# A change to a kernel

A Trainium2 kernel in Tile for eight cores. Each change is traced through the code before it is run; then its result is given, and at the end why.

## The inputs

From the reference program:

~~~python
kernel_name = 'mk_seq_preln_d1_jaxref_r4_1837bf'
_drawn_inputs = setup_float32
def setup_float32(seed: int=0):
    np.random.seed(seed)
    _w = jnp.asarray
    def _L0_attn_setup():
        import jax, jax.numpy as jnp
        import numpy as np
        MAX_WAVELENGTH = 10000.0
        NEG_INF = -1000000000.0
        def apply_rope(x):
            S, D = (x.shape[1], x.shape[-1])
            inv_freq = 1.0 / MAX_WAVELENGTH ** (jnp.arange(0, D, 2, dtype=jnp.float32) / D)
            t = jnp.arange(S, dtype=jnp.float32)[:, None] * inv_freq[None, :]
            emb = jnp.concatenate([t, t], axis=-1)
            cos = jnp.cos(emb)[None, :, None, :].astype(x.dtype)
            sin = jnp.sin(emb)[None, :, None, :].astype(x.dtype)
            x1, x2 = jnp.split(x, 2, axis=-1)
            rotated = jnp.concatenate([-x2, x1], axis=-1)
            return x * cos + rotated * sin
        key = jax.random.key(0)
        k1, k2, k3 = jax.random.split(key, 3)
        B, S, dim = (2, 512, 256)
        x = jax.random.normal(k1, (B, S, dim), dtype=jnp.float32)
        w_qkv = jax.random.normal(k2, (dim, 3 * dim), dtype=jnp.float32) * dim ** (-0.5)
        w_proj = jax.random.normal(k3, (dim, dim), dtype=jnp.float32) * dim ** (-0.5)
        b_proj = jnp.zeros((dim,), dtype=jnp.float32)
        return {'x': x, 'w_qkv': w_qkv, 'w_proj': w_proj, 'b_proj': b_proj}
    _L0_attn_in = _L0_attn_setup()
    def _L0_ffn_setup():
        import jax, jax.numpy as jnp
        import numpy as np
        INPUT_SIZE = 256
        OUTPUT_SIZE = 256
        key = jax.random.key(0)
        kx, kt, kp, ktn, kpn = jax.random.split(key, 5)
        x = jax.random.normal(kx, (8, 512, INPUT_SIZE), dtype=jnp.float32)
        theta = jax.random.normal(kt, (INPUT_SIZE, OUTPUT_SIZE), dtype=jnp.float32) * 0.02
        phi = jax.random.normal(kp, (INPUT_SIZE, OUTPUT_SIZE), dtype=jnp.float32) * 0.02
        theta_noise = jax.random.normal(ktn, (INPUT_SIZE, OUTPUT_SIZE), dtype=jnp.float32) * 0.01
        phi_noise = jax.random.normal(kpn, (INPUT_SIZE, OUTPUT_SIZE), dtype=jnp.float32) * 0.01
        return {'x': x, 'theta': theta, 'phi': phi, 'theta_noise': theta_noise, 'phi_noise': phi_noise}
    _L0_ffn_in = _L0_ffn_setup()
    _d = {'L0_attn_x': _L0_attn_in['x'], 'L0_attn_w_qkv': _L0_attn_in['w_qkv'], 'L0_attn_w_proj': _L0_attn_in['w_proj'], 'L0_attn_b_proj': _L0_attn_in['b_proj'], 'L0_ffn_theta': _L0_ffn_in['theta'], 'L0_ffn_phi': _L0_ffn_in['phi'], 'L0_ffn_theta_noise': _L0_ffn_in['theta_noise'], 'L0_ffn_phi_noise': _L0_ffn_in['phi_noise']}
    _x0 = _d['L0_attn_x']
    _d['L0_attn_x'] = jax.random.normal(jax.random.fold_in(jax.random.key(0), 1), (4, 2048, 256), dtype=_x0.dtype)
    del _x0
    return _d
def setup_float32(seed=0):
    import zlib
    import numpy as np
    out = dict(_drawn_inputs(seed))
    spreads = {'L0_attn_b_proj': (0.0, 0.1)}
    factors = {'L0_ffn_theta': 8.0, 'L0_ffn_theta_noise': 8.0}
    for name, (base, spread) in spreads.items():
        noise = np.random.default_rng([zlib.crc32(name.encode()), seed]).standard_normal(out[name].shape)
        drawn = base * np.exp(spread * noise) if base else spread * noise
        out[name] = jnp.asarray(drawn.astype(out[name].dtype))
    for name, factor in factors.items():
        out[name] = (out[name] * factor).astype(out[name].dtype)
    return out
def setup_inputs():
    return {k: jnp.asarray(v).astype(jnp.bfloat16) for k, v in setup_float32(0).items()}
~~~

## The kernel

This version passes the check below. Lines that stand in the diff are not repeated here, as marked.

~~~python
# ... lines 1 to 3 stand in the diff
from concourse.replica_groups import get_cc_xor_peer_info
FP32 = mybir.dt.float32
BF16 = mybir.dt.bfloat16
I32 = mybir.dt.int32
ACT = mybir.ActivationFunctionType
ALU = mybir.AluOpType
ENG = mybir.EngineType
S = 2048
D = 256
H = 16
HD = 16
NCH = 4
MAGIC = 12582912.0
TWO_PI = 6.283185307179586
def input_shard_spec():
    return {"L0_attn_x": (("core_a", "core_b"), None, None)}
def _tables():
    import ml_dtypes
    bf = ml_dtypes.bfloat16
    inv = 1.0 / 10000.0 ** (np.arange(0, HD, 2, dtype=np.float64) / HD)
    ang = np.arange(S, dtype=np.float64)[None, :] * np.concatenate([inv, inv])[:, None]
    ext = np.tile(np.concatenate([np.cos(ang), np.sin(ang)], 0), (4, 1)).astype(bf)
    own = np.stack([ext[:, p::2] for p in range(2)])
    k = np.arange(128)[:, None]
# ... lines 28 to 36 stand in the diff
    wqkv = ins["L0_attn_w_qkv"]
# ... lines 38 to 68 stand in the diff
            w = 4 // n
            for i in range(n):
                nc.sync.dma_start(
                    out=xs[c][:, i * w : i * w + w, :], in_=xv[:, 4 * c + i * w : 4 * c + i * w + w, :]
                )
        def load_rope(c):
            nc.sync.dma_start(out=rope[c][:], in_=rope_d[:, c * 512 : c * 512 + 512])
            nc.sync.dma_start(
# ... lines 77 to 88 stand in the diff
        nc.sync.dma_start(out=mask[:], in_=mask_d[bass.ds(par, 1), :, :].rearrange("q p n -> (q p) n"))
# ... lines 90 to 100 stand in the diff
            nc.vector.tensor_copy(wext[:, kt, :, 0:16], wv)
            nc.vector.tensor_copy(wext[:, kt, :, 24:32], wv[:, :, 0:8])
            nc.vector.tensor_scalar(wext[:, kt, :, 16:24], wv[:, :, 8:16], -1.0, None, ALU.mult)
        def wx(kind, kt, g):
            return wext[:, kt, 16 * kind + 4 * g : 16 * kind + 4 * g + 4, :].rearrange("p h d -> p (h d)")
# ... lines 106 to 123 stand in the diff
                out=wp_sb[32 * h : 32 * h + 16, :, :],
# ... lines 125 to 154 stand in the diff
                nc.vector.bn_stats(st[:, i, :], src(i))
# ... lines 156 to 241 stand in the diff
            steps = []
            for jp in range(2 * c):
                steps.append([(2 * jp, 256, 0), (2 * jp + 1, 256, 256)])
            steps.append([(4 * c, 256, 0), (4 * c + 1, 192, 256), (4 * c + 3, 64, 448)])
            steps.append([(4 * c + 2, 128, 0)])
# ... lines 247 to 258 stand in the diff
                                nc.tensor.matmul(
                                    sp[:, hh, col : col + w],
                                    lhsT=kx[kb // 4][r0 : r0 + 32, g, (kb % 4) * 128 : (kb % 4) * 128 + 128],
                                    rhs=qx[c][r0 : r0 + 32, g, 256 - w : 256],
                                    start=True,
                                    stop=True,
                                    tile_position=(r0, 0),
# ... lines 266 to 404 stand in the diff
~~~

## The check

Each version is built for the chip and then run in the instruction-level simulator with its race detector on. The run must end, and the outputs must be finite and agree with the reference within bounds. A version can fail by a data race, a semaphore race, a deadlock, NaN or inf, wrong values, a read of memory that it has not written, or a refusal by the build. The simulator fills memory that was never written with NaN and refuses most reads of bytes that still belong to an earlier tile. Tile gives a tile its slot at its first write; tiles of one tag take their slots in the order in which the code first writes them, while other ready work may be reordered; a deadlock over slots is found when the kernel is built.

## Change 1, to the kernel above

~~~diff
--- before.py
+++ after.py
@@ -1,3 +1,4 @@
+from contextlib import ExitStack
 import numpy as np
 import concourse.bass as bass
 from concourse import mybir
@@ -28,9 +29,16 @@
     j = np.arange(64)[None, :]
     mask = np.stack([2 * j + p >= k for p in range(2)]).astype(bf)
     eye16 = np.eye(16)
-    ssum = np.kron(np.eye(4), np.block([[eye16, eye16], [eye16, eye16]])).astype(bf)
-    ident = np.eye(128).astype(bf)
-    return ext, own, mask, ssum, ident
+    ssum = np.kron(np.eye(4), np.block([[eye16, eye16], [eye16, eye16]]))
+    gat = np.zeros((128, 4, 128))
+    bc = np.zeros((128, 4, 128))
+    for g in range(4):
+        for h in range(4):
+            gat[32 * h + 16, g, 32 * g + 8 * h : 32 * g + 8 * h + 8] = 1
+            bc[32 * g + 8 * h, g, 32 * h : 32 * h + 32] = 1
+    early = np.concatenate([np.eye(128), ssum], 1).astype(bf)
+    late = np.concatenate([gat.reshape(128, 512), bc.reshape(128, 512)], 1).astype(bf)
+    return ext, own, mask, early, late
 def kernel(tc, ins, outs):
     nc = tc.nc
     x = ins["L0_attn_x"]
@@ -38,31 +46,39 @@
     wproj = ins["L0_attn_w_proj"]
     bproj = ins["L0_attn_b_proj"]
     out = outs[0]
-    rope_np, own_np, mask_np, ssum_np, ident_np = _tables()
+    rope_np, own_np, mask_np, early_np, late_np = _tables()
     rope_d = nc.inline_tensor(rope_np, name="rope_tab")
     own_d = nc.inline_tensor(own_np, name="own_tab")
     mask_d = nc.inline_tensor(mask_np, name="mask_tab")
-    ssum_d = nc.inline_tensor(ssum_np, name="ssum_tab")
-    ident_d = nc.inline_tensor(ident_np, name="ident_tab")
+    early_d = nc.inline_tensor(early_np, name="early_tab")
+    late_d = nc.inline_tensor(late_np, name="late_tab")
     with (
         tc.sbuf_pool(name="const", bufs=1) as cst,
         tc.sbuf_pool(name="work", bufs=2) as wk,
-        tc.sbuf_pool(name="pt", bufs=8) as ptp,
+        tc.sbuf_pool(name="pt", bufs=10) as ptp,
         tc.psum_pool(name="spool", bufs=3) as sps,
         tc.psum_pool(name="accp", bufs=2) as accps,
+        tc.psum_pool(name="bgp", bufs=1) as bgps,
+        ExitStack() as stack,
     ):
-        nc.scalar.preload_act_table_set("trig_and_small")
         xs = [cst.tile([128, 4, D], BF16, name=f"xs{c}") for c in range(NCH)]
         rope = [cst.tile([128, 512], BF16, name=f"rope{c}") for c in range(NCH)]
         ropeq = [cst.tile([128, 256], BF16, name=f"ropeq{c}") for c in range(NCH)]
-        ident = cst.tile([128, 128], BF16, name="ident")
-        ssum = cst.tile([128, 128], BF16, name="ssum")
+        early_sb = cst.tile([128, 256], BF16, name="early_sb")
+        late_sb = cst.tile([128, 1024], BF16, name="late_sb")
+        ident, ssum = early_sb[:, 0:128], early_sb[:, 128:256]
+        gat = lambda g: late_sb[:, g * 128 : g * 128 + 128]
+        bcm = lambda g: late_sb[:, 512 + g * 128 : 640 + g * 128]
         mask = cst.tile([128, 64], BF16, name="mask")
         w_sb = cst.tile([128, 2, 3 * D], BF16, name="w_sb")
         wp_sb = cst.tile([128, 4, D], BF16, name="wp_sb")
         b_sb = cst.tile([128, D], BF16, name="b_sb")
         th = cst.tile([128, 4, 2, D], BF16, name="th")
         xown = cst.tile([128, 8, D], BF16, name="xown")
+        zero = cst.tile([128, 512], BF16, name="zero")
+        nc.vector.memset(zero[:], 0.0)
+        mhalf = cst.tile([128, 4], FP32, name="mhalf")
+        nc.vector.memset(mhalf[:], -0.5)
         xv = x.rearrange("o (t r) d -> r (o t) d", r=128)
         xo = x.rearrange("o (t r q) d -> (o q) r t d", q=2, r=128)
         def load_x(c, n=1):
@@ -77,12 +93,17 @@
                 out=ropeq[c][:],
                 in_=own_d[bass.ds(par, 1), :, c * 256 : c * 256 + 256].rearrange("q p n -> (q p) n"),
             )
+        def load_x0(eng, i):
+            eng.dma_start(out=xs[0][:, 2 * i : 2 * i + 2, :], in_=xv[:, 2 * i : 2 * i + 2, :])
+        load_x0(nc.sync, 0)
+        load_x0(nc.scalar, 1)
+        wv3 = wqkv.rearrange("(k p) n -> p k n", p=128)
+        nc.sync.dma_start(out=w_sb[:, :, 0:512], in_=wv3[:, :, 0:512])
+        nc.scalar.dma_start(out=early_sb[:], in_=early_d[:])
+        nc.scalar.dma_start(out=w_sb[:, :, 512:768], in_=wv3[:, :, 512:768])
+        nc.scalar.preload_act_table_set("trig_and_small")
         for i, nm in enumerate(["L0_ffn_theta", "L0_ffn_theta_noise", "L0_ffn_phi", "L0_ffn_phi_noise"]):
             nc.gpsimd.dma_start(out=th[:, i, :, :], in_=ins[nm].rearrange("(k p) n -> p k n", p=128))
-        load_x(0, 2)
-        nc.scalar.dma_start(out=w_sb[:], in_=wqkv.rearrange("(k p) n -> p k n", p=128))
-        nc.scalar.dma_start(out=ident[:], in_=ident_d[:])
-        nc.scalar.dma_start(out=ssum[:], in_=ssum_d[:])
         par = nc.sync.partition_id() % 2
         parpe = nc.tensor.partition_id() % 2
         load_rope(0)
@@ -90,11 +111,12 @@
         for c in range(1, NCH):
             load_x(c)
             load_rope(c)
+            if c == 1:
+                nc.sync.dma_start(out=late_sb[:], in_=late_d[:])
         nc.sync.dma_start(out=xown[:], in_=xo[bass.ds(par, 1), :, :, :].rearrange("q r t d -> (q r) t d"))
-        epsb = cst.tile([128, 1], FP32, name="epsb")
-        nc.gpsimd.memset(epsb[:], 1e-5)
-        ones32 = cst.tile([128, 32], BF16, name="ones32")
-        nc.gpsimd.memset(ones32[:], 1.0)
+        warm = sps.tile([128, 2, 512], FP32, name="s")
+        for i in range(10):
+            nc.tensor.matmul(warm[:, i % 2, :], lhsT=zero[:, 0:128], rhs=zero[:], start=True, stop=True)
         wext = cst.tile([128, 2, 32, 32], BF16, name="wext")
         for kt in range(2):
             wv = w_sb[:, kt, 0:512].rearrange("p (h d) -> p h d", d=16)
@@ -106,18 +128,19 @@
         cs = cst.tile([128, 2, 2, D], BF16, name="cs")
         tf = wk.tile([128, 2, 2, D], FP32, name="tf", bufs=1)
         tn = wk.tile([128, 2, 2, D], FP32, name="tn", bufs=1)
-        for k in range(2):
-            nc.gpsimd.tensor_add(tf[:, k], th[:, 2 * k], th[:, 2 * k + 1])
-            nc.scalar.activation(tn[:, k], tf[:, k], ACT.Copy, bias=MAGIC, scale=1.0 / TWO_PI)
-            nc.scalar.activation(tn[:, k], tn[:, k], ACT.Copy, bias=-MAGIC)
-            nc.gpsimd.tensor_scalar(tn[:, k], tn[:, k], -TWO_PI, None, ALU.mult)
-            nc.gpsimd.tensor_add(tf[:, k], tf[:, k], tn[:, k])
-            if k == 0:
-                nc.scalar.activation(tn[:, k], tf[:, k], ACT.Sin, scale=0.5)
-                nc.scalar.activation(cs[:, :, k, :], tn[:, k], ACT.Square, scale=2.0**0.5)
-            else:
-                sin_last = nc.scalar.activation(cs[:, :, k, :], tf[:, k], ACT.Sin)
-        nc.scalar.preload_act_table_set("natural_log_exp_and_others")
+        def ffn_weights():
+            for k in range(2):
+                nc.gpsimd.tensor_add(tf[:, k], th[:, 2 * k], th[:, 2 * k + 1])
+                nc.scalar.activation(tn[:, k], tf[:, k], ACT.Copy, bias=MAGIC, scale=1.0 / TWO_PI)
+                nc.scalar.activation(tn[:, k], tn[:, k], ACT.Copy, bias=-MAGIC)
+                nc.gpsimd.tensor_scalar(tn[:, k], tn[:, k], -TWO_PI, None, ALU.mult)
+                nc.gpsimd.tensor_add(tf[:, k], tf[:, k], tn[:, k])
+                if k == 0:
+                    nc.scalar.activation(tn[:, k], tf[:, k], ACT.Sin, scale=0.5)
+                    nc.scalar.activation(cs[:, :, k, :], tn[:, k], ACT.Square, scale=2.0**0.5)
+                else:
+                    sin_last = nc.scalar.activation(cs[:, :, k, :], tf[:, k], ACT.Sin)
+            nc.scalar.preload_act_table_set("natural_log_exp_and_others")
         nc.gpsimd.memset(wp_sb[:], 0.0)
         for h in range(4):
             nc.gpsimd.dma_start(
@@ -125,30 +148,15 @@
                 in_=wproj.rearrange("(g h d) n -> h d g n", g=4, h=4)[h],
             )
         nc.gpsimd.dma_start(out=b_sb[:], in_=bproj.rearrange("(o n) -> o n", o=1).partition_broadcast(128))
+        def xb_init():
+            nc.gpsimd.tensor_tensor(xb[:], xown[:], b_sb[:].unsqueeze(1).broadcast_to([128, 8, D]), ALU.add)
         xnT = [cst.tile([128, 2, 512], BF16, name=f"xnT{c}") for c in range(NCH)]
         kx = [cst.tile([128, 4, 512], BF16, name=f"kx{c}") for c in range(NCH)]
         qx = [cst.tile([128, 4, 256], BF16, name=f"qx{c}") for c in range(NCH)]
         vx = [cst.tile([128, 4, H, 32], BF16, name=f"vx{c}") for c in range(NCH)]
         xb = cst.tile([128, 8, D], FP32, name="xb")
         rbuf = cst.tile([128, 4, 8, 2, D], BF16, name="rbuf")
-        nc.gpsimd.memset(rbuf[:], 0.0)
-        def rsqrt_newton(v, n, tag):
-            y = wk.tile([128, n], FP32, name=f"ny{tag}")
-            a = wk.tile([128, n], FP32, name=f"na{tag}")
-            h = wk.tile([128, n], FP32, name=f"nh{tag}")
-            nc.vector.tensor_scalar(h[:], v, -0.5, None, ALU.mult)
-            nc.vector.tensor_scalar(
-                y[:].bitcast(I32), v.bitcast(I32), 1, None, ALU.logical_shift_right
-            )
-            nc.vector.tensor_scalar(
-                y[:].bitcast(I32), y[:].bitcast(I32), -1.0, float(0x5F3759DF), ALU.mult, ALU.add
-            )
-            for _ in range(3):
-                nc.vector.tensor_mul(a[:], y[:], y[:])
-                nc.vector.tensor_mul(a[:], a[:], h[:])
-                nc.vector.scalar_tensor_tensor(y[:], a[:], 1.5, y[:], ALU.add, ALU.mult)
-            return y
-        def layernorm(src, dst, n, tag, newton):
+        def layernorm(src, dst, n, tag):
             st = wk.tile([128, n, 6], FP32, name=f"st{tag}")
             mv = wk.tile([128, n, 2], FP32, name=f"mv{tag}")
             for i in range(n):
@@ -156,86 +164,97 @@
             for i in range(n):
                 nc.vector.bn_aggr(mv[:, i, :], st[:, i, :])
             rs = wk.tile([128, n], FP32, name=f"rs{tag}")
-            if newton:
-                nc.vector.tensor_scalar(rs[:], mv[:, :, 1], 1e-5, None, ALU.add)
-                rs = rsqrt_newton(rs[:], n, tag)
-            else:
-                nc.scalar.activation(rs[:], mv[:, :, 1], ACT.Ln, bias=epsb[:, 0:1])
-                nc.scalar.activation(rs[:], rs[:], ACT.Exp, scale=-0.5)
+            nc.gpsimd.tensor_scalar(rs[:], mv[:, :, 1], 1e-5, None, ALU.add)
+            nc.gpsimd.tensor_tensor(rs[:], rs[:], mhalf[:, 0:n], ALU.pow)
             for i in range(n):
                 nc.vector.tensor_scalar(
                     dst(i), src(i), mv[:, i, 0:1], rs[:, i : i + 1], ALU.subtract, ALU.mult
                 )
-        def bank2():
-            return sps.tile([128, 2, 512], FP32, name="s")
+        def sbank(dt=FP32):
+            return sps.tile([128, 2, 512] if dt == FP32 else [128, 2, 1024], dt, name="s")
+        def bank(early, dt=FP32):
+            if early:
+                return sbank(dt)[:, 0, :]
+            return bgps.tile([128, 512] if dt == FP32 else [128, 1024], dt, name="bg")[:]
         def prep_tasks(c, early):
             xn = wk.tile([128, 4, D], BF16, name="xn")
             qe = wk.tile([128, 4, 256], BF16, name="qe")
             def ln():
-                nc.gpsimd.memset(vx[c][:], 0.0)
-                layernorm(lambda i: xs[c][:, i, :], lambda i: xn[:, i, :], 4, "a", early)
+                layernorm(lambda i: xs[c][:, i, :], lambda i: xn[:, i, :], 4, "a")
+            def vinit():
+                nc.gpsimd.memset(vx[c][:, :, :, 17:32], 0.0)
+                nc.gpsimd.memset(vx[c][:, :, :, 16:17], 1.0)
             def tr():
-                tp = sps.tile([128, 2, 4, 128], BF16, name="s")
+                tp = bank(early, BF16).rearrange("p (a t n) -> p a t n", a=2, t=4)
                 for dt in range(2):
                     for t in range(4):
-                        nc.tensor.transpose(tp[:, dt, t, :], xn[:, t, dt * 128 : dt * 128 + 128], ident[:])
-                nc.vector.tensor_copy(xnT[c][:].rearrange("p a n -> p (a n)"), tp[:].rearrange("p a t n -> p (a t n)"))
-            def k(gp):
-                kp = bank2()
+                        nc.tensor.transpose(tp[:, dt, t, :], xn[:, t, dt * 128 : dt * 128 + 128], ident)
+                nc.vector.tensor_copy(xnT[c][:].rearrange("p a n -> p (a n)"), tp.rearrange("p a t n -> p (a t n)"))
+            def k(g):
+                kp = bank(early)
+                for dt in range(2):
+                    nc.tensor.matmul(kp, lhsT=wx(1, dt, g), rhs=xnT[c][:, dt, :], start=dt == 0, stop=dt == 1)
+                nc.vector.tensor_mul(kx[c][:, g, :], kp, rope[c][:])
+            def q1(gp):
+                qp = bank(early)
                 for j in range(2):
                     for dt in range(2):
                         nc.tensor.matmul(
-                            kp[:, j, :], lhsT=wx(1, dt, 2 * gp + j), rhs=xnT[c][:, dt, :], start=dt == 0, stop=dt == 1
-                        )
-                nc.vector.tensor_mul(
-                    kx[c][:, 2 * gp : 2 * gp + 2, :], kp[:], rope[c][:].unsqueeze(1).broadcast_to([128, 2, 512])
-                )
-            def q1():
-                qp = bank2()
-                for g in range(4):
-                    for dt in range(2):
-                        nc.tensor.matmul(
-                            qp[:, g // 2, (g % 2) * 256 : (g % 2) * 256 + 256],
-                            lhsT=wx(0, dt, g),
+                            qp[:, j * 256 : j * 256 + 256],
+                            lhsT=wx(0, dt, 2 * gp + j),
                             rhs=xnT[c][:, dt, :].rearrange("p (j q) -> p q j", q=2)[:, bass.ds(parpe, 1), :],
                             start=dt == 0,
                             stop=dt == 1,
                         )
                 nc.vector.tensor_mul(
-                    qe[:],
-                    qp[:].rearrange("p a (b n) -> p (a b) n", b=2),
-                    ropeq[c][:].unsqueeze(1).broadcast_to([128, 4, 256]),
-                )
-            def q2():
-                qs = bank2()
-                for a in range(2):
-                    nc.tensor.matmul(
-                        qs[:, a, :],
-                        lhsT=ssum[:],
-                        rhs=qe[:, 2 * a : 2 * a + 2, :].rearrange("p g n -> p (g n)"),
-                        start=True,
-                        stop=True,
-                    )
-                dst, src = qx[c][:].rearrange("p g n -> p (g n)"), qs[:].rearrange("p a n -> p (a n)")
+                    qe[:, 2 * gp : 2 * gp + 2, :],
+                    qp.rearrange("p (b n) -> p b n", b=2),
+                    ropeq[c][:].unsqueeze(1).broadcast_to([128, 2, 256]),
+                )
+            def q2(gp):
+                qs = bank(early)
+                nc.tensor.matmul(
+                    qs,
+                    lhsT=ssum,
+                    rhs=qe[:, 2 * gp : 2 * gp + 2, :].rearrange("p g n -> p (g n)"),
+                    start=True,
+                    stop=True,
+                )
+                dst = qx[c][:, 2 * gp : 2 * gp + 2, :].rearrange("p g n -> p (g n)")
                 if c == 0:
-                    nc.scalar.copy(dst, src)
+                    nc.scalar.copy(dst, qs)
                 else:
-                    nc.vector.tensor_copy(dst, src)
-            def v():
-                vp = bank2()
-                for t in range(4):
+                    nc.vector.tensor_copy(dst, qs)
+            def v(tp):
+                vp = bank(early)
+                for t in range(2):
                     for dt in range(2):
                         nc.tensor.matmul(
-                            vp[:, t // 2, (t % 2) * 256 : (t % 2) * 256 + 256],
-                            lhsT=xnT[c][:, dt, t * 128 : t * 128 + 128],
+                            vp[:, t * 256 : t * 256 + 256],
+                            lhsT=xnT[c][:, dt, (2 * tp + t) * 128 : (2 * tp + t) * 128 + 128],
                             rhs=w_sb[:, dt, 512:768],
                             start=dt == 0,
                             stop=dt == 1,
                         )
                 nc.vector.tensor_copy(
-                    vx[c][:, :, :, 0:16], vp[:].rearrange("p a (b h d) -> p (a b) h d", b=2, d=16)
-                )
-            return [ln, tr, q1, lambda: k(0), q2, v, lambda: k(1)]
+                    vx[c][:, 2 * tp : 2 * tp + 2, :, 0:16], vp.rearrange("p (b h d) -> p b h d", b=2, d=16)
+                )
+            L = lambda f, *a: lambda: f(*a)
+            return [
+                ln,
+                L(lambda: (tr(), vinit())),
+                L(q1, 0),
+                L(k, 0),
+                L(q2, 0),
+                L(v, 0),
+                L(v, 1),
+                L(k, 1),
+                L(q1, 1),
+                L(q2, 1),
+                L(k, 2),
+                L(k, 3),
+            ]
+        ob = {}
         on = {}
         def attn_steps(c, g):
             st = {}
@@ -247,12 +266,15 @@
             nseg = sum(len(s) for s in steps)
             res = []
             seen = 0
+            meng = nc.gpsimd if c < 2 else nc.vector
+            if g == 0:
+                ob[c] = wk.tile([128, 4, 256], BF16, name="ob")
             for step in steps:
                 width = step[-1][2] + step[-1][1]
                 pts = []
                 def score(step=step, width=width, pts=pts):
                     for hp in range(2):
-                        sp = bank2()
+                        sp = sbank()
                         for kb, w, col in step:
                             for hh in range(2):
                                 r0 = 32 * (2 * hp + hh)
@@ -266,139 +288,186 @@
                                 )
                         pt = ptp.tile([128, 2, 512], BF16, name="pt")
                         nc.scalar.activation(pt[:, :, 0:width], sp[:, :, 0:width], ACT.Exp, scale=0.25)
-                        for kb, w, col in step:
-                            if kb >= 4 * c:
-                                nc.vector.tensor_mul(
-                                    pt[:, :, col : col + 64],
-                                    pt[:, :, col : col + 64],
-                                    mask[:].unsqueeze(1).broadcast_to([128, 2, 64]),
-                                )
+                        if step[0][0] == 4 * c:
+                            p2 = pt[:].rearrange("p h (s n) -> p h s n", s=2)[:, :, :, 0:64]
+                            meng.tensor_tensor(
+                                p2, p2, mask[:].unsqueeze(1).unsqueeze(1).broadcast_to([128, 2, 2, 64]), ALU.mult
+                            )
+                            p1 = pt[:, :, 448:512]
+                            meng.tensor_tensor(p1, p1, mask[:].unsqueeze(1).broadcast_to([128, 2, 64]), ALU.mult)
+                        elif step[0][0] == 4 * c + 2:
+                            p1 = pt[:, :, 0:64]
+                            meng.tensor_tensor(p1, p1, mask[:].unsqueeze(1).broadcast_to([128, 2, 64]), ALU.mult)
                         pts.append(pt)
                 def value(step=step, pts=pts, seen=seen):
                     if seen == 0:
-                        st["acc"] = accps.tile([128, 2, 256], FP32, name="acc")
+                        st["acc"] = accps.tile([128, 256], FP32, name="acc")
                     acc = st["acc"]
                     for i, (kb, w, col) in enumerate(step):
-                        first, last = seen + i == 0, seen + i == nseg - 1
-                        for part in range(2):
-                            for h in range(4):
-                                nc.tensor.matmul(
-                                    acc[32 * h : 32 * h + 32, part, 256 - w : 256],
-                                    lhsT=vx[kb // 4][:, kb % 4, 4 * g + h, :] if part == 0 else ones32[:],
-                                    rhs=pts[h // 2][:, h % 2, col : col + w],
-                                    start=first and part == 0,
-                                    stop=last,
-                                    tile_position=(0, 32 * h),
-                                    skip_group_check=True,
-                                )
+                        for h in range(4):
+                            nc.tensor.matmul(
+                                acc[32 * h : 32 * h + 32, 256 - w : 256],
+                                lhsT=vx[kb // 4][:, kb % 4, 4 * g + h, :],
+                                rhs=pts[h // 2][:, h % 2, col : col + w],
+                                start=seen + i == 0,
+                                stop=seen + i == nseg - 1,
+                                tile_position=(0, 32 * h),
+                                skip_group_check=True,
+                            )
                     if seen + len(step) == nseg:
-                        rec = wk.tile([128, 256], FP32, name="rec")
-                        nc.vector.reciprocal(rec[:], acc[:, 1, :])
-                        o = wk.tile([128, 256], BF16, name="on", bufs=8)
-                        nc.vector.tensor_mul(o[:], acc[:, 0, :], rec[:])
-                        on[c, g] = o
+                        nc.vector.tensor_copy(ob[c][:, g, :], acc[:])
                 res.append((score, value))
                 seen += len(step)
             return res
+        def norm(c, gs):
+            if gs[0] == 0:
+                on[c] = wk.tile([128, 4, 256], BF16, name="on")
+            st = {}
+            def n1():
+                lp = bank(False)
+                for g in gs:
+                    nc.tensor.matmul(
+                        lp[:, 0:256], lhsT=gat(g), rhs=ob[c][:, g, :], start=g == gs[0], stop=g == gs[-1]
+                    )
+                lo, hi = 32 * gs[0], 32 * gs[-1] + 32
+                st["rec"] = rec = wk.tile([128, 256], BF16, name="rec")
+                if len(gs) < 4:
+                    nc.gpsimd.memset(rec[:], 0.0)
+                with nc.allow_low_precision("bf16 like the probabilities"):
+                    nc.vector.reciprocal(rec[lo:hi, :], lp[lo:hi, 0:256])
+            def n2(gp):
+                bp = bank(False)
+                for i, g in enumerate(gp):
+                    nc.tensor.matmul(bp[:, i * 256 : i * 256 + 256], lhsT=bcm(g), rhs=st["rec"][:], start=True, stop=True)
+                n = len(gp)
+                nc.vector.tensor_mul(
+                    on[c][:, gp[0] : gp[0] + n, :],
+                    bp[:, 0 : 256 * n].rearrange("p (g n) -> p g n", g=n),
+                    ob[c][:, gp[0] : gp[0] + n, :],
+                )
+            return [n1] + [(lambda gp=gs[i : i + 2]: n2(gp)) for i in range(0, len(gs), 2)]
         def finish_tasks(c):
             st = {}
+            tail = c == NCH - 1
             def f1():
                 x1 = st["x1"] = wk.tile([128, 2, D], FP32, name="x1")
-                pp = bank2()
+                pp = bank(tail)
                 for t in range(2):
                     for g in range(4):
                         nc.tensor.matmul(
-                            pp[:, 0, t * D : t * D + D],
-                            lhsT=on[c, g][:, t * 128 : t * 128 + 128],
+                            pp[:, t * D : t * D + D],
+                            lhsT=on[c][:, g, t * 128 : t * 128 + 128],
                             rhs=wp_sb[:, g, :],
                             start=g == 0,
                             stop=g == 3,
                         )
                 nc.vector.tensor_add(
-                    x1[:].rearrange("p t d -> p (t d)"), pp[:, 0, :], xb[:, 2 * c : 2 * c + 2, :].rearrange("p t d -> p (t d)")
+                    x1[:].rearrange("p t d -> p (t d)"), pp, xb[:, 2 * c : 2 * c + 2, :].rearrange("p t d -> p (t d)")
                 )
                 st["xn2"] = xn2 = wk.tile([128, 2, D], BF16, name="xn2")
-                layernorm(lambda i: x1[:, i, :], lambda i: xn2[:, i, :], 2, "b", False)
+                layernorm(lambda i: x1[:, i, :], lambda i: xn2[:, i, :], 2, "b")
             def f2():
-                tp = sps.tile([128, 2, 2, 128], BF16, name="s")
+                tp = bank(tail, BF16)[:, 0:512].rearrange("p (t a n) -> p t a n", t=2, a=2)
                 for t in range(2):
                     for dt in range(2):
-                        nc.tensor.transpose(tp[:, t, dt, :], st["xn2"][:, t, dt * 128 : dt * 128 + 128], ident[:])
+                        nc.tensor.transpose(tp[:, t, dt, :], st["xn2"][:, t, dt * 128 : dt * 128 + 128], ident)
                 st["x2T"] = wk.tile([128, 2, 2, 128], BF16, name="x2T")
-                nc.vector.tensor_copy(st["x2T"][:], tp[:])
-            def f3():
-                fp = bank2()
-                for t in range(2):
-                    for dt in range(2):
-                        nc.tensor.matmul(
-                            fp[:, t, :],
-                            lhsT=st["x2T"][:, t, dt, :],
-                            rhs=cs[:, dt].rearrange("p a n -> p (a n)"),
-                            start=dt == 0,
-                            stop=dt == 1,
-                        )
-                sq = wk.tile([128, 2, 2, D], FP32, name="sq")
-                nc.scalar.activation(sq[:].rearrange("p t a n -> p t (a n)"), fp[:], ACT.Square)
+                nc.vector.tensor_copy(st["x2T"][:], tp)
+                st["sq"] = wk.tile([128, 2, 2, D], FP32, name="sq")
+            def f3(t):
+                fp = bank(tail)
+                for dt in range(2):
+                    nc.tensor.matmul(
+                        fp,
+                        lhsT=st["x2T"][:, t, dt, :],
+                        rhs=cs[:, dt].rearrange("p a n -> p (a n)"),
+                        start=dt == 0,
+                        stop=dt == 1,
+                    )
+                nc.scalar.activation(st["sq"][:, t].rearrange("p a n -> p (a n)"), fp, ACT.Square)
+            def f4():
+                sq = st["sq"]
                 v = wk.tile([128, 2, D], FP32, name="v")
                 nc.vector.tensor_add(v[:], sq[:, :, 0, :], sq[:, :, 1, :])
                 nc.vector.tensor_scalar(v[:], v[:], 1e-18, None, ALU.max)
                 nc.scalar.activation(v[:], v[:], ACT.Ln)
                 nc.scalar.activation(v[:], v[:], ACT.Exp, scale=0.5)
                 nc.vector.tensor_add(rbuf[:, 0, 2 * c : 2 * c + 2, 0, :], st["x1"][:], v[:])
-            return [f1, f2, f3]
+            return [f1, f2, lambda: f3(0), lambda: f3(1), f4]
         ov = out.rearrange("b (t r q) d -> r b t (q d)", q=2, r=128)
-        with tc.collective(replica_groups=[list(range(8))], shared_outs=[rbuf[:]], sems=NCH) as cc:
-            def send(c):
-                for arm in tc.SwitchCoreId([ENG.Pool]):
-                    r = arm.logical % 8
-                    if r == 0:
-                        if c == 0:
-                            cc.wait_entry_barrier(synchronizes=[rbuf[:]])
-                        cc.wait_inc(cc.sems[c], n_inc[0], acquire=[rbuf[:, :, 2 * c : 2 * c + 2]])
-                    else:
-                        to = get_cc_xor_peer_info(arm.logical, r, node_id_4=arm.node_id_4)
-                        for t in range(2 * c, 2 * c + 2):
-                            cc.remote_dma(
-                                rbuf[:, r // 2, t, r % 2, :],
-                                rbuf[:, 0, t, 0, :],
-                                remote_sem=cc.sems[c],
-                                pid=to.peer_pid,
-                                routing_id=to.peer_routing_id,
-                                dma_engine_mask=to.peer_dma_mask,
-                            )
-                for b in range(4):
-                    nc.sync.dma_start(
-                        out=ov[:, b, 2 * c : 2 * c + 2, :],
-                        in_=rbuf[:, b, 2 * c : 2 * c + 2].rearrange("p t q d -> p t (q d)"),
-                    )
-            n_inc = [0]
-            for r in range(1, 8):
-                n_inc[0] += 2 * bin(get_cc_xor_peer_info(r, r).peer_dma_mask).count("1")
+        col = {}
+        def open_collective():
+            nc.sync.dma_start(
+                out=rbuf[:].rearrange("p b t q d -> p (b t) (q d)"), in_=zero[:].unsqueeze(1).broadcast_to([128, 32, 512])
+            )
+            col["cc"] = stack.enter_context(
+                tc.collective(replica_groups=[list(range(8))], shared_outs=[rbuf[:]], sems=NCH)
+            )
+        n_inc = 0
+        for r in range(1, 8):
+            n_inc += 2 * bin(get_cc_xor_peer_info(r, r).peer_dma_mask).count("1")
+        def send(c):
+            cc = col["cc"]
+            for arm in tc.SwitchCoreId([ENG.Pool]):
+                r = arm.logical % 8
+                if r == 0:
+                    if c == 0:
+                        cc.wait_entry_barrier(synchronizes=[rbuf[:]])
+                    cc.wait_inc(cc.sems[c], n_inc, acquire=[rbuf[:, :, 2 * c : 2 * c + 2]])
+                else:
+                    to = get_cc_xor_peer_info(arm.logical, r, node_id_4=arm.node_id_4)
+                    for t in range(2 * c, 2 * c + 2):
+                        cc.remote_dma(
+                            rbuf[:, r // 2, t, r % 2, :],
+                            rbuf[:, 0, t, 0, :],
+                            remote_sem=cc.sems[c],
+                            pid=to.peer_pid,
+                            routing_id=to.peer_routing_id,
+                            dma_engine_mask=to.peer_dma_mask,
+                        )
+            for b in range(4):
+                nc.sync.dma_start(
+                    out=ov[:, b, 2 * c : 2 * c + 2, :],
+                    in_=rbuf[:, b, 2 * c : 2 * c + 2].rearrange("p t q d -> p t (q d)"),
+                )
+        with tc.manual_schedule(engines={ENG.Activation}):
             t0 = prep_tasks(0, True)
             for f in t0[:5]:
                 f()
-            nc.gpsimd.tensor_tensor(xb[:], xown[:], b_sb[:].unsqueeze(1).broadcast_to([128, 8, D]), ALU.add)
+            ffn_weights()
+            t1 = prep_tasks(1, True)
+            later = []
             bg = {
-                0: t0[5:] + prep_tasks(1, True),
-                1: finish_tasks(0) + [lambda: send(0)] + prep_tasks(2, False),
-                2: finish_tasks(1) + [lambda: send(1)] + prep_tasks(3, False),
-                3: finish_tasks(2) + [lambda: send(2)],
+                0: t0[5:] + t1,
+                1: prep_tasks(2, False)
+                + [xb_init, open_collective]
+                + norm(0, [0, 1, 2, 3])
+                + finish_tasks(0)
+                + [lambda: send(0)],
+                2: norm(1, [0, 1, 2, 3]) + finish_tasks(1) + [lambda: send(1)] + prep_tasks(3, False),
+                3: norm(2, [0, 1, 2, 3]) + finish_tasks(2) + [lambda: send(2)],
             }
             pend = None
             for c in range(NCH):
-                steps = [s for g in range(4) for s in attn_steps(c, g)]
+                steps = [(s, g) for g in range(4) for s in attn_steps(c, g)]
                 tasks = list(bg[c])
-                every = max(1, len(steps) // (len(tasks) + 1))
-                for i, (score, value) in enumerate(steps):
+                done = 0
+                for i, ((score, value), g) in enumerate(steps):
                     score()
                     if pend:
                         pend()
                     pend = value
-                    if tasks and i % every == every - 1:
-                        tasks.pop(0)()
-                while tasks:
-                    tasks.pop(0)()
+                    want = min(len(tasks), len(tasks) * (i + 1) // max(1, int(len(steps) * 0.85)))
+                    while done < want:
+                        tasks[done]()
+                        done += 1
+                    if c == 3 and g == 3 and i % len(steps) == len(steps) - 4:
+                        for f in norm(3, [0, 1, 2]):
+                            f()
+                while done < len(tasks):
+                    tasks[done]()
+                    done += 1
             pend()
-            for f in finish_tasks(3):
+            for f in norm(3, [3]) + finish_tasks(3):
                 f()
             send(3)
~~~

### Trace

1. Hunks in order.
 - Tables: `ssum` and `ident` merge into `early`; `gat` and `bc` form `late`.
 - Pools: `pt` goes 8 to 10, and `tc.psum_pool(name="bgp", bufs=1)` is added beside `spool` (3) and `accp` (2).
 - Tiles and loads: `early_sb`, `late_sb`, `zero` and `mhalf` are new, the loads are split over two queues, and `epsb` and `ones32` go.
 - PE warm-up on tag `s`; the FFN weights become a function; the `rbuf` memset becomes a DMA.
 - Layernorm uses a GpSimd `pow`; prep is split into 12 one-bank tasks on tag `s` or `bg`.
 - Attention: masks are merged, `acc` shrinks to `[128, 256]`, and the sum moves to row 16 of each head.
 - `norm` is new, finish is split in five, the collective opens mid-kernel, and Activation is scheduled manually.

2. Tables. `gat[32 * h + 16, g, 32 * g + 8 * h : ...]` sends the sum row of head h to output rows 32g+8h to 32g+8h+7. For h = 0..3 these fill 32g..32g+31, and four groups fill all 128. `bc` reads row 32g+8h back and spreads it over 32h..32h+31. `late` is [128, 1024]; `bcm(3)` is 896:1024, in bounds. `early` is [128, 256] with the identity first, matching `early_sb[:, 0:128]`.

3. PSUM space. `sbank` is `[128, 2, 512]` FP32, 4096 bytes, two banks; with bufs=3 that is six. Its BF16 form `[128, 2, 1024]` is also 4096 bytes. `acc` was `[128, 2, 256]`, 2048 bytes, so two slots made eight in the old kernel. The new `acc` is 1024 bytes with bufs still 2; `bg` is 2048 bytes with bufs=1. In raw bytes: 12288 + 2048 + 2048 = 16384, exactly a partition's PSUM.

4. Does that raw sum apply? Tile's allocation pads a PSUM tile to one bank, and two live tiles never share a bank. So each `acc` slot still takes 2048 bytes: 12288 + 4096 + 2048 = 18432 bytes, nine banks. The Trainium skill's PSUM page gives eight 2 KiB banks, 16 KiB per partition. All three pools are opened in the same `with` and live to its end, so none can reuse another's space. Under the stated padding the total is one bank over. Only packing both 1 KiB accumulators into one bank would fit.

5. If they were packed, would accumulation break? `value` calls run in sequence through `pend`, so in code order all of group g's matmuls stand before group g+1 sets `start`. In that order a clear of the bank's bits harms no open sum. The copy `nc.vector.tensor_copy(ob[c][:, g, :], acc[:])` would share a bank with the next group's PE writes and would need an ordering by bank. That hazard exists only with packing.

6. Inputs. `load_x0(nc.sync, 0)` and `load_x0(nc.scalar, 1)` fill blocks 0:2 and 2:4 of `xs[0]`. `w_sb` arrives as 0:512 and 512:768. `late_sb` is loaded at c == 1, and its first reader is `norm(0, ...)`. `zero` is set before the warm matmuls and before the `rbuf` DMA, whose source has 32*512 = 16384 elements, as `rbuf` has 4*8*2*256.

7. Layernorm. `mv`, `rs` and `mhalf` are all SBUF, so GpSimd may reach them; eps is added before the power -0.5. The Trainium skill does not say whether GpSimd lacks `pow`, so no refusal follows from it. The mean still comes from `mv[:, i, 0:1]`.

8. Chunk 0 prep: `t0[:5]` is ln, tr with vinit, q1(0), k(0), q2(0), which gives groups 0 and 1 their queries and group 0 its keys. Background: 19 tasks over 8 steps with divisor 6. At i=0 want is 3: v(0), v(1), k(1). At i=1 the first value reads `vx[0]`, whose columns 0:16 are written by v, 16 by 1.0, 17:32 by 0. Want is then 6: q1(1), q2(1), k(2). At i=2 group 1 scores with k(1). At i=2 want is 9, so k(3) comes before group 3. Want is 19 at i=5, so chunk 1 is ready before c=1.

9. Masks at c=1: the step (4,256,0),(5,192,256),(7,64,448) is masked at 0:64, 256:320 and 448:512; `p2` covers the first two and `p1` the third. Step (6,128,0) masks 0:64. All four blocks agree with the removed loop. `meng` reads SBUF only.

10. Does norm read a half-written `ob`? At c=2 there are 21 tasks and divisor 20, so n1 is issued at i=0, but `pend()` precedes it and writes `ob[1][:, 3, :]`. At c=3 group 3 covers i=24..31; the early `norm(3, [0, 1, 2])` is at i=28, and group 2's last value ran at i=24. `rec` is zeroed first, then rows 0:96 are filled, so rows 96:128 hold 0 rather than 1/0. The last call fills 96:128 for group 3. Row 16 of `on` is about 1 and meets a zero row of `wp_sb`.

11. Slots in one-deep `bg`: n1 finishes its read in `reciprocal` before n2 writes; f1, f2, f3 each empty the tile within the task. Activation order follows code order, as do the tags, so no cycle shows. `ob` and `on` have two slots, and chunk c is finished during chunk c+1.

12. Collective: the zeroing DMA precedes `tc.collective`, and `send(0)` keeps `wait_entry_barrier(synchronizes=[rbuf[:]])`. Sums go to `cc.sems[c]`, with the same increment total as before. `xb_init` runs before `finish_tasks(0)`. The context closes through `stack`, ahead of the pools.

13. Weighing: values, masks and ordering trace clean. The PSUM total is the one definite conflict: six plus two plus one banks against eight, met at build on every schedule. The remaining doubt is whether the builder packs the 1 KiB `acc` slots after all, against the stated padding. The forecast is a refusal for lack of PSUM space.

Verdict before the run: the build refuses it (chance of passing: 36 in 100).

### Result

The version was refused by the build.

~~~text
ValueError: Not enough space for pool "bgp" with 2 kb per partition, max_allocated=0 in MemoryType.PSUM. There was 0 banks left
Pool allocated at kernel.py:75
~~~

## Trying a fix

Step 4 found it: `spool` takes six banks and `accp`'s two padded slots the other two, hence "0 banks left" for `bgp`, whose 2 kb is one bank. The repair gives `accp` one slot, making 6 + 1 + 1 = 8, because only one accumulator is open at a time.

~~~diff
--- before.py
+++ after.py
@@ -58,5 +58,5 @@
         tc.sbuf_pool(name="pt", bufs=10) as ptp,
         tc.psum_pool(name="spool", bufs=3) as sps,
-        tc.psum_pool(name="accp", bufs=2) as accps,
+        tc.psum_pool(name="accp", bufs=1) as accps,
         tc.psum_pool(name="bgp", bufs=1) as bgps,
         ExitStack() as stack,
~~~

All eight banks are now assigned and none is over. A group's first value matmul waits until the copy into `ob` has released the previous `acc`; that copy needs only earlier matmuls, so no slot cycle arises. `spool` keeps three slots. The remaining risk is a second fault hidden by the refusal, such as GpSimd `pow` or the collective opened inside `tc.manual_schedule` and closed after it. A pass is more likely than not. Chance of passing: 77 in 100.

The patched version passed the check.

The pass confirms that the bank count was the fault and that nothing behind it failed; the version was not run on a chip. The patch cures the shortage. It gives up the overlap of one group's copy with the next group's first value matmul. `spool` at `bufs=2` would also fit by count, untested. "that copy needs only earlier matmuls" is false: the first copy into `ob[2]` also waits for the last use of `ob[0]`.

## Why change 1 failed

PSUM space is counted in whole banks over all pools open together. Tile's padding rule rounds each slot up to 2 KiB, and the Trainium skill's page "PSUM — Partial Sum Buffer" gives eight banks per partition. Before the change the two pools filled PSUM exactly, with nothing spare. Halving `acc` below a bank therefore freed nothing for a third pool.

On a chip. The build refuses this version, so no program exists and nothing reaches a chip.

On a chip. The build refuses this version, so no program exists and nothing reaches a chip.

The trace in hindsight. The forecast was right, and step 4 decided it; the message settles the doubt in step 13 about packing. Step 4's "Only packing both 1 KiB accumulators into one bank would fit." holds only for the slots as written: the patched version packs nothing and fits with one `acc` slot. Step 1's "12 one-bank tasks" is false: `ln` takes no bank, and with `early` set each tile of tag `s` takes a two-bank slot. In step 12 the word "Sums" is wrong: `cc.remote_dma` copies rows of `rbuf`, and `cc.sems[c]` takes only increments. The patched version's pass settles step 7's doubt about `pow` for the build and the simulator.

To carry over. When a change adds a PSUM pool, count the banks of every pool open at once, rounding each slot up to a whole 2 KiB bank; shrinking a tile that already fits one bank frees nothing unless `bufs` falls or tiles are merged.
